# A change to a kernel

A Trainium2 kernel in raw Bass. Each change is traced through the code before it is run; then its result is given, and at the end why.

## The inputs

The reference program's inputs, by name, type and shape:

~~~text
x: float32 [32, 128, 256]
ctx_1024: float32 [32, 128, 256]
L0_attn_past_kv: float32 [16, 16, 16]
L0_attn_W_qkv: float32 [256, 768]
L0_attn_gn_weight: float32 [16]
L0_attn_gn_bias: float32 [16]
L0_xattn_Wq: float32 [256, 256]
L0_xattn_Wk: float32 [256, 256]
L0_xattn_Wv: float32 [256, 256]
L0_xattn_Wo: float32 [256, 256]
L0_xattn_bo: float32 [256]
L0_ffn_router_w: float32 [8, 256]
L0_ffn_w_fc: float32 [8, 256, 1024]
L0_ffn_b_fc: float32 [8, 1024]
L0_ffn_w_proj: float32 [8, 1024, 256]
L0_ffn_b_proj: float32 [8, 256]
~~~

## The kernel

This version passes the check below. Parts that the changes do not touch are left out, as marked.

~~~python
import concourse.bass as bass
from concourse import mybir
from contextlib import ExitStack
import numpy as np
B, T, C = 32, 128, 256
N_TOK = B * T
NH, HD = 16, 16
E, H = 8, 1024
P = 128
NCH = C // P
TW = 32
NT = P // TW
PAIR = TW // HD
HPT = NCH * PAIR
HC = H // P
SLOT = 256
HALVES = SLOT // P
ROW = C + 2
CAP = N_TOK + SLOT
EPS = 1e-5
SCALE = 1.0 / float(np.sqrt(HD))
CROSS = float(NH * HD)
# ... lines 23 to 29 stand in the diff
EARLY = 4
EARLY_SEQ = 27
MOST = 2 * N_TOK // SLOT + E + EARLY
BITS = 10 * P + 2 * TW
SMALL = 2 * P + 33
class At:
    def __init__(self, n):
        self.n, self.r, self.g = n, n % ROUND, n // ROUND
    def exists(self):
        return 0 <= self.n < B
# ... lines 40 to 48 left out
def decoder_kernel(nc, x, turned, kv_blocks, w_qkv, gn_scale, gn_shift, wq_t, wk_t, wv_t, wo_t, bo,
# ... lines 50 to 55 left out
    with ctx:
# ... lines 57 to 68 left out
        bfc_s = sb("bfc_s", [P, E, HC])
# ... lines 70 to 76 left out
        WROW = NCH * H + HC * C
# ... lines 78 to 84 left out
        h_f = [sb(f"h_f{i}", [P, SLOT]) for i in range(2)]
        h_hi = [sb(f"h_hi{i}", [P, SLOT], f32r) for i in range(4)]
        h_lo = [sb(f"h_lo{i}", [P, SLOT], f32r) for i in range(4)]
        xs_hi = sb("xs_hi", [P, NCH, SLOT], f32r)
        xs_lo = sb("xs_lo", [P, NCH, SLOT], f32r)
# ... lines 90 to 160 left out
        l2var = ab("l2var", [P, 1])
        l2rstd = ab("l2rstd", [P, 1])
# ... lines 163 to 177 left out
        w_hi = [w_hi0, sb("w_hi1", [P, WROW], f32r)]
        w_lo = [w_lo0, sb("w_lo1", [P, WROW], f32r)]
# ... lines 180 to 182 left out
        last_nm = sb("last_nm", [P, NLAST, 4])
        last_rs = sb("last_rs", [P, NLAST, 4])
        last_st = sb("last_st", [P, NLAST, 4, 6])
        last_mv = sb("last_mv", [P, NLAST, 4, 2])
        last_ve = sb("last_ve", [P, NLAST, 4])
# ... lines 188 to 195 stand in the diff
            ret_scores ret_decayed ret_done y_sums gn_mean gn_moments gn_chain gn_rstd y_back xb_done y_centred
            ln1_chain ln1_var ln1_rstd x1_done x1_bo_done x1_T x1_T_out qx qx_out
            max_scores att_maxed max_twice max_T max_hi_out max_split max_out att_scores att_exp att_done o_out o_turned
            rden_done att_norm att_back att_back_out att_proj
            ln2_chain ln2_var ln2_rstd x2_done x2_again x2_T x2_T_out logits lg_out
            top_chain gap_done picked ranked rank_read put_chain placed share_chain shared
            tab_chain counts_ready tab_ready raw_split raw_hi w_ready early_padded
            rows_turned rows_in xs_chain xs_ready fc_done h_done h_split
# ... lines 204 to 213 left out
        s_added = [sem(f"rows_added{half}") for half in range(HALVES)]
        s_last = [sem(f"last_loaded{b}") for b in range(NLAST)]
        CONSTS_EXPERT = 2
        EVER = 1
# ... lines 218 to 227 left out
        def run(stage, c, *more):
            if c.exists():
                stage(c, *more)
# ... lines 231 to 240 left out
        def apart(eng):
            eng.sem_inc(s["passed"], 1)
# ... lines 243 to 255 left out
        def _(sp):
# ... lines 257 to 279 left out
            def early_rows(g):
                if g:
                    sp.wait_ge(s["rows_turned"], g + EVER)
                    sp.wait_ge(s["meta_ready"], g + EVER)
# ... lines 284 to 287 left out
            def step(k):
# ... lines 289 to 305 left out
                if k == LEAD - 1:
                    sp.dma_start(bfc_s[:, :, :], b_fc).then_inc(s["consts_expert"], 16)
                    sp.dma_start(bproj_s[:, :, :].rearrange("p e c -> p (e c)"),
                                 b_proj.rearrange("e c -> (e c)").partition_broadcast(P))\
                        .then_inc(s["consts_expert"], 16)
# ... lines 311 to 321 left out
            def expert(e, par, n_slots, before, has_next, has_after):
# ... lines 323 to 328 left out
                with sp.Fori(0, n_slots) as j:
                    sp.wait_ge(s["rows_turned"], before + j + EVER)
                    sp.wait_ge(s["meta_ready"], before + j + EVER)
# ... lines 332 to 354 left out
        def _(pe):
            mm, tr = nc.tensor.matmul, nc.tensor.transpose
# ... lines 357 to 387 left out
            def ret_scores(c):
                pe.wait_ge(s["qk_out"], c.n + 1)
                for k in range(NCH):
                    at = slice(k * PAIR * T, (k + 1) * PAIR * T)
# ... lines 392 to 402 left out
            def ret_values(c):
# ... lines 404 to 412 left out
                for k in range(NCH):
                    at = slice(k * T, (k + 1) * T)
# ... lines 415 to 423 left out
            def gn_mean(c):
                pe.wait_ge(s["y_sums"], c.n + 1)
                mm(ps_y[:, C:C + 2], stat_w, y_sums[:, :], start=True, stop=True).then_inc(s["gn_mean"], 1)
            def y_back(c):
                if not first(c, 1):
                    pe.wait_ge(s["qx_out"], c.n)
# ... lines 430 to 432 left out
            def x1_turn(c):
                pe.wait_ge(s["x1_done"], c.n + 1)
                for k in range(NCH):
                    last = tr(ps_g[:, k * P:(k + 1) * P], x1[:, k * P:(k + 1) * P], ident)
                last.then_inc(s["x1_T"], 1)
            def qx(c):
                pe.wait_ge(s["x1_T_out"], c.n + 1)
                if first(c, 1):
                    pe.wait_ge(s["got_late"], 64)
                for m in range(NCH):
                    for k in range(NCH):
                        last = mm(ps_g[:, m * P:(m + 1) * P], wq_s[:, k, m * P:(m + 1) * P], x1T[:, k, :],
                                  start=(k == 0), stop=(k == NCH - 1))
                last.then_inc(s["qx"], 1)
            def columns(r, b):
                return ps_s[r][:, :].rearrange("p (h s) -> p h s", s=T)[:, :, tile(b)]
            def max_scores(c):
                pe.wait_ge(s["qx_out"], c.n + 1)
                if first(c, 1):
                    pe.wait_ge(s["bits_out"], 1)
                for k in range(NCH):
                    for j in range(PAIR):
                        at = slice((k * PAIR + j) * T, (k * PAIR + j + 1) * T)
                        for r in range(NT):
                            if k == 0 and j == 0:
                                if first(c, 1):
                                    pe.wait_ge(s["ret_decayed"], 4 + r + 1)
                                else:
                                    pe.wait_ge(s["att_exp"], 4 * (c.n - 1) + r + 1)
# ... lines 462 to 470 left out
            def max_turn(c):
                pe.wait_ge(s["max_twice"], c.n + 1)
                if first(c, 1):
                    pe.wait_ge(s["gn_moments"], 2)
                else:
                    pe.wait_ge(s["o_out"], c.n)
                tr(ps_y[:, 0:T], row_max[:, :, :].rearrange("p r i -> p (r i)"), ident).then_inc(s["max_T"], 1)
            def att_scores(c):
                for k in range(NCH):
                    at = slice(k * PAIR * T, (k + 1) * PAIR * T)
# ... lines 481 to 490 left out
                pe.wait_ge(s["max_out"], c.n + 1)
                for r in range(NT):
                    mm(ps_s[r][:, :], ones_f[tile(r), :], max_rows[tile(r), :, :].rearrange("p i t -> p (i t)"),
                       start=False, stop=True).then_inc(s["att_scores"], 1)
            def att_values(c):
                pe.wait_ge(s["att_exp"], 4 * (c.n + 1))
                if c.n + 2 < B:
                    pe.wait_ge(s["gn_moments"], c.n + 3)
                for i in range(HPT):
                    at = slice(i * T, (i + 1) * T)
# ... lines 501 to 505 left out
            def o_turn(c):
                pe.wait_ge(s["o_out"], c.n + 1)
                if not first(c, 1):
                    pe.wait_ge(s["lg_out"], c.n)
                for i in range(HPT):
                    last = tr(ps_f[:, i * P:(i + 1) * P], att_o[:, i, :], ident)
                last.then_inc(s["o_turned"], 1)
            def att_back(c):
                pe.wait_ge(s["att_norm"], c.n + 1)
# ... lines 515 to 518 left out
            def att_proj(c):
                pe.wait_ge(s["att_back_out"], c.n + 1)
# ... lines 521 to 530 left out
            def logits(c):
                pe.wait_ge(s["x2_T_out"], c.n + 1)
                for k in range(NCH):
                    last = mm(ps_f[:, 0:E], x2T[:, k, :], rt_s[:, k, :], start=(k == 0), stop=(k == NCH - 1))
                last.then_inc(s["logits"], 1)
            def rank(c):
                pe.wait_ge(s["picked"], c.n + 1)
                if c.n + 1 < B:
                    pe.wait_ge(s["ln2_chain"], LN2 * (c.n + 1) + 1)
                mm(ps_f[:, 0:E], before_b, hot_b[:, :], start=True, stop=True)
                mm(ps_f[:, E:2 * E], ones_b, hot_b[:, :], start=True, stop=True).then_inc(s["ranked"], 1)
            def idle(n, left=ones_b, right=bits[:, 0:4 * P], to=ps_prep):
                for i in range(n):
                    mm(to[:, :], left, right, start=True, stop=True)
            def step(k):
# ... lines 546 to 551 left out
                run(att_scores, At(k - 2))
                run(ret_values, At(k))
                run(rank, At(k - 4))
                run(prep_kx, At(k + 1))
                run(x2_turn, At(k - 3))
                run(gn_mean, At(k))
                run(y_back, At(k))
                run(max_scores, At(k - 1))
# ... lines 560 to 567 stand in the diff
            pe.wait_ge(s["warm_zeroed"], 1)
            idle(START_IDLE, y_sq[:, 0:TW * 2].bitcast(bf16), y_sq[:, :].bitcast(bf16))
            def turn_rows(g):
# ... lines 571 to 589 stand in the diff
            def proj(g, j, whi, wlo):
                if j == 0:
                    pe.wait_ge(s["y_biased"], HALVES * g + EVER)
                pe.wait_ge(s["h_split"], HC * g + j + 1 + EVER)
                at = NCH * H + j * C
                for half in range(HALVES):
                    cols = slice(half * P, (half + 1) * P)
                    for n, (v, w) in enumerate(((h_hi, whi), (h_lo, whi), (h_hi, wlo))):
                        last = mm(ps_out[half], v[j % 4][:, cols], w[:, at:at + C],
                                  start=(j == 0 and n == 0 and half == 0), stop=(j == HC - 1 and n == 2 and half == HALVES - 1))
                last.then_inc(s["y_done"], 1)
            def slot(g, par, beside=None):
                pe.wait_ge(s["xs_ready"], g + 1)
                for j in range(HC + 3):
                    if j < HC:
                        fc(g, j, w_hi[par], w_lo[par])
                    if j >= 3:
                        proj(g, j - 3, w_hi[par], w_lo[par])
                    if j == 5:
# ... lines 609 to 623 stand in the diff
                if j == 10:
                    logits(At(B - 1))
            def rank_last(j):
# ... lines 627 to 675 stand in the diff
                apart(pe)
                with pe.Fori(0, n_slots) as i:
                    slot(before + i, par)
            experts(expert, slots)
        @block.scalar
        def _(act):
            A = nc.scalar.activation
# ... lines 683 to 709 left out
            def v_out(c):
                act.wait_ge(s["prep_v"], c.n + 1)
                A(own_columns(v_ret), ps_prep[:, 0:C].rearrange("p (g j d) -> p g j d", j=PAIR, d=HD), ACT.Copy)
                A(v_att[c.r][:, :, 0:HD], ps_prep[:, C:2 * C].rearrange("p (h d) -> p h d", d=HD), ACT.Copy)\
                    .then_inc(s["v_out"], 1)
            def y_out(c):
                act.wait_ge(s["ret_done"], c.n + 1)
                A(y_raw[:, :], ps_y[:, 0:C], ACT.Copy, accum_out=y_sums[:, 0:1])
                A(y_sq[:, :], ps_y[:, 0:C], ACT.Square, accum_out=y_sums[:, 1:2]).then_inc(s["y_sums"], 1)
            def x1_T_out(c):
                act.wait_ge(s["x1_T"], c.n + 1)
                A(x1T[:, :, :].rearrange("p k t -> p (k t)"), ps_g, ACT.Copy).then_inc(s["x1_T_out"], 1)
            def qx_out(c):
                act.wait_ge(s["qx"], c.n + 1)
                for j in range(PAIR):
                    last = A(qx_own[c.r % 2][:, :, j, :], ps_g.rearrange("p (k t) -> p k t", k=NCH), ACT.Copy,
                             scale=own_head[j])
                last.then_inc(s["qx_out"], 1)
            def max_hi_out(c):
                act.wait_ge(s["max_T"], c.n + 1)
                A(max_hi[:, :], ps_y[:, 0:T], ACT.Copy).then_inc(s["max_hi_out"], 1)
            def max_out(c):
                act.wait_ge(s["max_split"], c.n + 1)
                for i in range(HPT):
                    last = A(max_rows[:, i, :], max_part[:, :], ACT.Copy, scale=slot_rows[i])
                last.then_inc(s["max_out"], 1)
            def att_exp(c, r):
                act.wait_ge(s["att_scores"], 4 * c.n + r + 1)
                A(att_p[:, r, :], ps_s[r][:, :], ACT.Exp, scale=SCALE).then_inc(s["att_exp"], 1)
            def o_out(c):
                act.wait_ge(s["att_done"], c.n + 1)
                A(att_o[:, :, :].rearrange("p i t -> p (i t)"), ps_y[:, :], ACT.Copy).then_inc(s["o_out"], 1)
            def att_back_out(c):
                act.wait_ge(s["att_back"], c.n + 1)
                A(attT[:, :, :].rearrange("p k t -> p (k t)"), ps_f[:, 0:C], ACT.Copy)\
                    .then_inc(s["att_back_out"], 1)
            def x2_T_out(c):
                act.wait_ge(s["x2_T"], c.n + 1)
                A(x2T[:, :, :].rearrange("p k t -> p (k t)"), ps_f[:, 0:C], ACT.Copy).then_inc(s["x2_T_out"], 1)
            def x2_again(c):
                act.wait_ge(s["x2_done"], c.n + 1)
                A(x2_row[c.r][1][:, 0:C], x2_row[c.r][0][:, 0:C], ACT.Copy).then_inc(s["x2_again"], 1)
            PIECE = WROW // HC
            def split_hi(e, par, j):
                at = slice(j * PIECE, (j + 1) * PIECE)
                if j == 0:
                    act.wait_ge(s_wraw, 32 * (e + 1))
                A(w_hi[par][:, at], w_raw[:, at], ACT.Copy).then_inc(s["raw_hi"], 1)
            def step(k):
# ... lines 759 to 765 left out
                for r in range(2, NT):
                    run(att_exp, At(k - 2), r)
                run(kx_out, At(k + 1))
                if k == -1:
                    for dst, src, done in late_loads:
                        act.dma_start(dst, src).then_inc(s[done], 16)
# ... lines 772 to 780 stand in the diff
                    for j in range(SPLITS):
                        split_hi(0, 0, SPLITS * (k - SPLIT) + j)
            def between():
                act.wait_ge(s["got_mix"], 32)
                A(kvb[:, :, :], kvb_raw, ACT.Copy, scale=CROSS).then_inc(s["kvb_scaled"], 1)
                act.wait_ge(s["cleared"], 1)
            def bits_out():
                A(bits[:, :], bits_f, ACT.Copy).then_inc(s["bits_out"], 1)
# ... lines 789 to 808 stand in the diff
                        beside(j)
                xs_high(g + 1)
            def copies_last(j):
                if j == 3:
                    att_back_out(At(B - 1))
                if j == 6:
# ... lines 815 to 844 stand in the diff
            slot(EARLY - 1, 0, None, lambda j: slots.append(count(act, j)))
            def expert(e, par, n_slots, before, has_next, has_after):
                slot(before, e, (e + 1, 1 - par) if has_next else None)
                if has_after:
# ... lines 849 to 860 left out
        def _(dve):
# ... lines 862 to 868 left out
            def att_max(c, r):
                dve.wait_ge(s["max_scores"], 4 * c.n + r + 1)
                V.reduce_max(row_max[:, r, 0:HPT], ps_s[r][:, :].rearrange("p (h s) -> p h s", s=T), AX.X)\
                    .then_inc(s["att_maxed"], 1)
            def max_twice(c):
                dve.wait_ge(s["att_maxed"], 4 * (c.n + 1))
                V.tensor_copy(row_max[:, :, HPT:2 * HPT], row_max[:, :, 0:HPT]).then_inc(s["max_twice"], 1)
            def max_split(c):
                dve.wait_ge(s["max_hi_out"], c.n + 1)
                V.scalar_tensor_tensor(out=max_part[:, :], in0=max_hi[:, :].bitcast(f32), scalar=low_rows,
                                       in1=ps_y[:, 0:T], op0=ALU.mult, op1=ALU.subtract).then_inc(s["max_split"], 1)
            def gn_moments(c):
                dve.wait_ge(s["gn_mean"], c.n + 1)
                V.tensor_copy(gm[:, :], ps_y[:, C:C + 2]).then_inc(s["gn_moments"], 1)
            def gn_centre(c):
# ... lines 884 to 887 left out
                V.scalar_tensor_tensor(out=y_c[:, :], in0=ps_g, scalar=gm[:, 0:1], in1=gnw[:, :],
                                       op0=ALU.subtract, op1=ALU.mult).then_inc(s["y_centred"], 1)
# ... lines 890 to 897 left out
            def ln1_sum(c):
                dve.wait_ge(s["ln1_chain"], LN1 * c.n + 2)
                apart(dve)
                V.bn_aggr(l1mv[:, :], l1st[:, :]).then_inc(s["ln1_chain"], 1)
                dve.wait_ge(s["ln1_chain"], LN1 * c.n + 3)
                V.tensor_scalar(l1var[:, :], l1mv[:, 1:2], EPS, None, ALU.add).then_inc(s["ln1_var"], 1)
            def ln1_norm(c):
                dve.wait_ge(s["ln1_rstd"], c.n + 1)
                if not first(c, 1):
                    dve.wait_ge(s["x1_bo_done"], c.n)
                V.tensor_scalar(x1[:, :], x1_pre[:, :], l1mv[:, 0:1], l1rstd[:, 0:1], ALU.subtract, ALU.mult)\
                    .then_inc(s["x1_done"], 1)
            def att_norm(c):
                dve.wait_ge(s["o_turned"], c.n + 1)
                o = ps_f[:, :].rearrange("p (i r d) -> p i r d", i=HPT, r=NT)
                V.reciprocal(rden[:, :, :], o[:, :, :, HD]).then_inc(s["rden_done"], 1)
                dve.wait_ge(s["rden_done"], c.n + 1)
                V.tensor_tensor(att_n[:, :, :, :], o[:, :, :, 0:HD],
                                rden[:, :, :].unsqueeze(3).to_broadcast([P, HPT, NT, HD]), ALU.mult)\
                    .then_inc(s["att_norm"], 1)
            def ln2_stats(c):
# ... lines 919 to 924 left out
                V.tensor_scalar(l2var[:, :], l2mv[:, 1:2], EPS, None, ALU.add).then_inc(s["ln2_var"], 1)
            def ln2_norm(c):
                dve.wait_ge(s["ln2_rstd"], c.n + 1)
                if not first(c, 4):
                    dve.wait_ge(s_sent[c.r], 32 * c.g)
                    dve.wait_ge(s_total[c.r], 16 * c.g)
                V.tensor_scalar(x2_row[c.r][0][:, 0:C], x2_pre[:, :], l2mv[:, 0:1], l2rstd[:, 0:1],
                                ALU.subtract, ALU.mult).then_inc(s["x2_done"], 1)
            def lg_out(c):
                dve.wait_ge(s["logits"], c.n + 1)
                V.tensor_copy(lg[:, :], ps_f[:, 0:E]).then_inc(s["lg_out"], 1)
            def pick(c):
                dve.wait_ge(s["lg_out"], c.n + 1)
# ... lines 938 to 942 left out
                V.tensor_tensor(gap[:, :], top[:, 1:2], top[:, 0:1], ALU.subtract).then_inc(s["gap_done"], 1)
# ... lines 944 to 947 left out
                V.tensor_tensor(hot_b[:, :], hot[:, 0, :], hot[:, 1, :], ALU.add).then_inc(s["picked"], 1)
            def put(c):
                ch = Chain(dve, s["put_chain"], PUT * c.n)
                dve.wait_ge(s["ranked"], c.n + 1)
                ch.link(V.tensor_tensor(place[:, :], ps_f[:, 0:E], filled[:, :], ALU.add))
                V.tensor_tensor(filled[:, :], ps_f[:, E:2 * E], filled[:, :], ALU.add).then_inc(s["rank_read"], 1)
                ch.link(V.tensor_tensor(place2[:, :, :], hot[:, :, :],
                                        place[:, :].unsqueeze(1).to_broadcast([P, 2, E]), ALU.mult))
                ch.link(V.reduce_sum(pos_f[:, :], place2[:, :, :], AX.X))
                ch.link(V.tensor_copy(pos[c.r][:, :], pos_f[:, :]))
                dve.sem_inc(s["placed"], 1)
                if c.n == EARLY_SEQ - 1:
                    V.tensor_scalar(filled[:, 0:1], filled[:, 0:1], float(EARLY * SLOT), None, ALU.max)
            PIECE = WROW // HC
            def last_hi(e, par):
                at = slice((HC - 1) * PIECE, HC * PIECE)
                dve.wait_ge(s["raw_hi"], HC * (e + 1) - 1)
                V.tensor_copy(w_hi[par][:, at], w_raw[:, at]).then_inc(s["raw_hi"], 1)
            def split_lo(e, par, j):
                at = slice(j * PIECE, (j + 1) * PIECE)
                dve.wait_ge(s["raw_hi"], HC * e + j + 1)
                last = V.tensor_tensor(w_lo[par][:, at], w_raw[:, at], w_hi[par][:, at].bitcast(f32),
                                       ALU.subtract)
                last.then_inc(s["w_ready"], 1)
                if j == HC - 1:
                    dve.wait_ge(s["w_ready"], HC * (e + 1))
                    dve.sem_inc(s["raw_split"], 1)
            def step(k):
                for r in range(NT):
                    run(ret_decay, At(k), r)
                run(ln2_stats, At(k - 3))
                run(pick, At(k - 4))
                run(ln2_norm, At(k - 3))
                run(put, At(k - 4))
# ... lines 982 to 995 stand in the diff
            V.memset(gelu_warm[:, :], 0.0)
            V.memset(y_sq[:, :], 0.0).then_inc(s["warm_zeroed"], 1)
            V.memset(v_ret[:, :, :], 0.0)
            for i in range(4):
# ... lines 1000 to 1009 left out
            V.tensor_copy(tok[:, :], lane).then_inc(s["zeroed"], 1)
            dve.wait_ge(s["zeroed"], 1)
            def take_rows(g):
                dve.wait_ge(s_rows, 16 * (g + 1))
# ... lines 1014 to 1020 stand in the diff
                ch = Chain(dve, s["tab_chain"], 0)
                row = tab_f
                V.memset(row[0:1, 3, :], 1.0)
                ch.link(V.tensor_tensor(row[0:1, 2, :], filled[0:1, :], region[0:1, :], ALU.subtract))
                V.tensor_copy(tab_i[0:1, 2, :], row[0:1, 2, :]).then_inc(s["counts_ready"], 1)
                ch.link(V.tensor_scalar(row[0:1, 0, :], row[0:1, 2, :], float(SLOT - 1), None, ALU.add))
# ... lines 1027 to 1030 left out
                ch.link(V.tensor_scalar(row[0:1, 0, :], row[0:1, 0, :], 1.0, None, ALU.max))
                ch.link(V.tensor_tensor_scan(row[0:1, 1, :], row[0:1, 3, :], row[0:1, 0, :], float(EARLY),
                                             ALU.mult, ALU.add))
                ch.link(V.tensor_copy(row[0:1, 3, 0:1], row[0:1, 1, E - 1:E]))
                ch.link(V.tensor_scalar(row[0:1, 3, 1:2], row[0:1, 1, E - 1:E], 16.0, None, ALU.mult))
# ... lines 1036 to 1048 stand in the diff
                        last_hi(*split_to)
                    if split_to:
# ... lines 1051 to 1056 stand in the diff
                take_rows(g + 1)
                dve.wait_ge(s["y_done"], HC * (g + 1))
                for half in range(HALVES):
                    V.tensor_tensor(y_b[:, half, :], ps_out[half], bproj_s[:, e, :], ALU.add)\
                        .then_inc(s["y_biased"], 1)
                for half in range(HALVES):
                    dve.wait_ge(s_added[half], 16 * (g + EVER))
                    apart(dve)
                V.tensor_copy(meta_i[:, :], meta[:, :, 1])
                dve.wait_ge(s["y_biased"], HALVES * (g + 1) + EVER)
                for half in range(HALVES):
# ... lines 1068 to 1084 stand in the diff
                    pick(At(B - 1))
                if j == 2:
                    put(At(B - 1))
# ... lines 1088 to 1117 stand in the diff
            slot(EARLY - 1, 0, None, lambda j: slots.append(count(dve, j)))
            def expert(e, par, n_slots, before, has_next, has_after):
                slot(before, e, (e + 1, 1 - par) if has_next else None)
                with dve.If(n_slots > 1):
                    with dve.Fori(1, n_slots) as i:
                        slot(before + i, e)
# ... lines 1124 to 1135 left out
            def last_norm(b):
# ... lines 1137 to 1140 left out
                V.tensor_scalar(last_out[b][:, 0, :], last_in[b][:, 0, :], last_mv[:, b, 0, 0:1],
                                last_rs[:, b, 0:1], ALU.subtract, ALU.mult).then_inc(s["last_dve"], 1)
# ... lines 1143 to 1148 left out
        def _(pool):
            G = nc.gpsimd
            def xb_(c):
# ... lines 1152 to 1154 left out
                G.tensor_tensor(xb[:, :], x_t[c.r][:, :], gnb[:, :], ALU.add).then_inc(s["xb_done"], 1)
# ... lines 1156 to 1163 left out
            def shares(c):
# ... lines 1165 to 1173 left out
                G.tensor_tensor(tok[:, :], tok[:, :], t_c, ALU.add).then_inc(s["shared"], 1)
                pool.wait_ge(s["shared"], c.n + 1)
            def rstd(c, out_ap, var_ap, wait, done):
                pool.wait_ge(s[wait], c.n + 1)
                G.tensor_tensor(out_ap, var_ap, half_neg[:, 0:1], ALU.pow).then_inc(s[done], 1)
            def x1_bo_(c):
# ... lines 1180 to 1182 left out
                G.tensor_tensor(x1_bo[c.r][:, :], x1[:, :], bo_s[:, :], ALU.add).then_inc(s["x1_bo_done"], 1)
            def send(c):
                pool.wait_ge(s["placed"], c.n + 1)
                apart(pool)
                pool.wait_ge(s["x2_again"], c.n + 1)
                apart(pool)
                for k in range(2):
                    G.indirect_dma_start(sent_flat, bass.IndirectOffsetOnAxis(pos[c.r][:, k:k + 1], 0),
                                         x2_row[c.r][k][:, :], None).then_inc(s_sent[c.r], 16)
            def add(g, before):
                for half in range(HALVES):
                    pool.wait_ge(s["y_weighted"], HALVES * g + half + 1)
                    apart(pool)
                    pool.wait_ge(s_added[1 - half], 16 * (before + EVER))
                    apart(pool)
                    G.indirect_dma_start(total, bass.IndirectOffsetOnAxis(meta_i[:, half:half + 1], 0),
                                         y_w[:, half, :], None, compute_op=ALU.add)\
                        .then_inc(s_added[half], 16)
            def drain():
                rstd(At(B - 3), l2rstd[:, :], l2var[:, :], "ln2_var", "ln2_rstd")
                shares(At(B - 4))
                send(At(B - 4))
                shares(At(B - 3))
# ... lines 1206 to 1219 stand in the diff
                    add(g, 0)
            def step(k):
# ... lines 1222 to 1229 stand in the diff
            pool.wait_ge(s["got_small"], 16)
            pool.wait_ge(s["got_late"], 64)
            pool.wait_ge(s["zeroed"], 1)
            pool.wait_ge(s["early_padded"], 16 * EARLY)
            for half in range(HALVES):
                G.dma_start(total[N_TOK + half * P:N_TOK + (half + 1) * P, :], pad_row[:, half, 0:C])\
                    .then_inc(s_added[half], 16 * EVER)
# ... lines 1237 to 1250 left out
def shape_constants():
# ... lines 1252 to 1272 left out
    for half in range(HALVES):
# ... lines 1274 to 1278 left out
    for b in range(NT):
        at = slice((2 + b) * P, (3 + b) * P)
        bits[:, at] = (p[None, :] == TW * b + q[:, None]) & (q[:, None] < TW - 1)
        bits[q == TW - 1, at] = p < TW * b
        at = slice((6 + b) * P, (7 + b) * P)
# ... lines 1284 to 1286 left out
    at = slice(10 * P, 10 * P + TW)
    bits[:, at] = np.where((c[None, :] > q[:, None]) | (q[:, None] == TW - 1), NEG, 0.0)
    at = slice(10 * P + TW, 10 * P + 2 * TW)
    bits[:, at] = np.where((c[None, :] < q[:, None]) | (q[:, None] == 0), NEG, 0.0)
    return decay, small, bits
def kernel(**inputs):
# ... lines 1293 to 1297 left out
    for h in range(NH):
        at = h * HD % P
# ... lines 1300 to 1325 left out
~~~

## The check

Each version is built for the chip and then run in the instruction-level simulator with its race detector on. The run must end, and the outputs must be finite and agree with the reference within bounds. A version can fail by a data race, a semaphore race, a deadlock, NaN or inf, wrong values, a read of memory that it has not written, or a refusal by the build. The simulator fills memory that was never written with NaN and refuses most reads of bytes that still belong to an earlier tile. The race detector takes semaphore waits and drains, with what follows from them, as order. Queue order serves between TensorE's matmuls and transposes, except in the row-tile case below; on another engine it does not order a compute instruction's write after an earlier compute instruction's read, whatever the distance. It also counts as data races, when nothing orders them, two engines on one PSUM bank and 32-partition quadrant, reads included; two matmuls from different row tiles of one tiling mode into one bank and quadrant; and two Pool instructions in which different Q7 cores both read or both write the same 16 partitions, the cores being counted from each operand's start partition. A wait on an engine's compute instruction covers its earlier compute instructions. Most reads of SBUF or PSUM bytes last written under another tensor's name are refused, padding included.

## Change 1, to the kernel above

~~~diff
--- before.py
+++ after.py
@@ -23,7 +23,7 @@
 NEG = -1.0e30
 LEAD = 8
 ROUND = 4
-SPLIT = B - 11
+SPLIT = B - 12
 SPLITS = 1
 START_IDLE = 9
 DRAIN_IDLE = 3
@@ -188,8 +188,12 @@
         bank = [ctx.enter_context(nc.psum_tensor(f"bank{i}", [P, 512], f32)) for i in range(8)]
         ps_s, (ps_prep, ps_y, bank_g, ps_f) = bank[0:NT], bank[NT:8]
         ps_g = bank_g[:, 0:C]
-        ps_h = bank[0:4]
-        ps_xs = ps_prep
+        def ps_h(g, j):
+            if isinstance(g, int) and g == 0:
+                return ps_prep[:, 0:SLOT]
+            return bank[j % 4][:, 0:SLOT]
+        def ps_xs(g):
+            return ps_y if isinstance(g, int) and g == 1 else ps_prep
         ps_out = [bank_g[:, half * C:(half + 1) * C] for half in range(HALVES)]
         names = """got_small got_wqk got_wk got_wv got_decay got_mix got_gn got_late consts_expert warm_zeroed kvb_scaled bits_out zeroed cleared_first cleared
             prep_qk qk_out prep_v v_out prep_kx kx_out
@@ -560,8 +564,9 @@
                 run(att_values, At(k - 2))
                 run(prep_qk, At(k + 1))
                 run(logits, At(k - 3))
-                run(max_turn, At(k - 1))
-                run(o_turn, At(k - 2))
+                if k < B - 1:
+                    run(max_turn, At(k - 1))
+                    run(o_turn, At(k - 2))
             def between():
                 pe.wait_ge(s["got_small"], 16)
                 pe.wait_ge(s["cleared"], 1)
@@ -571,19 +576,24 @@
                 pe.wait_ge(s_rows, 16 * (g + 1))
                 for k in range(NCH):
                     for half in range(HALVES):
-                        last = tr(ps_xs[:, k * SLOT + half * P:k * SLOT + (half + 1) * P],
+                        last = tr(ps_xs(g)[:, k * SLOT + half * P:k * SLOT + (half + 1) * P],
                                   rows[:, half, k * P:(k + 1) * P], ident)
                 last.then_inc(s["rows_turned"], 1)
             def fc(g, j, whi, wlo):
-                if j >= 4:
+                if isinstance(g, int) and g == 0:
+                    if j >= 1:
+                        pe.wait_ge(s["h_done"], j + EVER)
+                elif j >= 4:
                     pe.wait_ge(s["h_done"], HC * g + j - 3 + EVER)
                 else:
                     pe.wait_ge(s["h_done"], HC * g + EVER)
+                if isinstance(g, int) and g == 1 and j < NT:
+                    pe.wait_ge(s["att_exp"], 4 * (B - 1) + j + 1)
                 n = 0
                 for k in range(NCH):
                     at = k * H + j * P
                     for w, v in ((whi, xs_hi), (whi, xs_lo), (wlo, xs_hi)):
-                        last = mm(ps_h[j % 4][:, 0:SLOT], w[:, at:at + P], v[:, k, :],
+                        last = mm(ps_h(g, j), w[:, at:at + P], v[:, k, :],
                                   start=(n == 0), stop=(n == 3 * NCH - 1))
                         n += 1
                 last.then_inc(s["fc_done"], 1)
@@ -609,15 +619,21 @@
                         turn_rows(g + 1)
                     if beside:
                         beside(j)
+            def fc0(j):
+                if j == 0:
+                    pe.wait_ge(s["w_ready"], HC)
+                    pe.wait_ge(s["xs_ready"], 1)
+                fc(0, j, w_hi[0], w_lo[0])
+            def proj0(j):
+                proj(0, j, w_hi[0], w_lo[0])
             def rank_out(j):
-                if j == 0:
-                    logits(At(B - 2))
                 if j == 1:
                     o_turn(At(B - 1))
                 if j == 3:
                     att_back(At(B - 1))
                 if j == 4:
                     att_proj(At(B - 1))
+                if j == 6:
                     rank(At(B - 2))
                 if j == 8:
                     x2_turn(At(B - 1))
@@ -627,49 +643,62 @@
                 if j == 3:
                     rank(At(B - 1))
             def drain():
-                idle(DRAIN_IDLE)
+                x1_turn(At(B - 1))
+                pe.wait_ge(s["v_out"], B)
+                pe.sem_inc(s["rows_turned"], EVER)
+                turn_rows(0)
+                max_turn(At(B - 2))
+                o_turn(At(B - 3))
+                qx(At(B - 1))
                 att_back(At(B - 3))
-                x1_turn(At(B - 1))
-                idle(DRAIN_IDLE)
                 att_proj(At(B - 3))
-                qx(At(B - 1))
+                fc0(0)
                 att_scores(At(B - 2))
                 rank(At(B - 4))
                 x2_turn(At(B - 3))
                 max_scores(At(B - 1))
                 logits(At(B - 3))
-                pe.sem_inc(s["rows_turned"], EVER)
-                turn_rows(0)
                 att_values(At(B - 2))
+                fc0(1)
                 max_turn(At(B - 1))
                 pe.wait_ge(s["qx_out"], B)
-                idle(DRAIN_IDLE, to=bank_g)
+                proj0(0)
+                fc0(2)
                 o_turn(At(B - 2))
-                idle(DRAIN_IDLE, to=bank_g)
+                proj0(1)
+                fc0(3)
                 att_back(At(B - 2))
-                idle(DRAIN_IDLE, to=bank_g)
+                proj0(2)
+                fc0(4)
+                att_scores(At(B - 1))
                 att_proj(At(B - 2))
-                att_scores(At(B - 1))
+                proj0(3)
+                fc0(5)
                 rank(At(B - 3))
-                idle(DRAIN_IDLE, to=bank_g)
+                proj0(4)
+                fc0(6)
                 x2_turn(At(B - 2))
-                idle(DRAIN_IDLE, to=bank_g)
+                proj0(5)
+                fc0(7)
+                logits(At(B - 2))
+                pe.wait_ge(s["max_split"], B)
+                turn_rows(1)
+                proj0(6)
+                proj0(7)
+                pe.wait_ge(s["xs_ready"], 2)
                 att_values(At(B - 1))
             steps(step, between)
-            pe.wait_ge(s["v_out"], B)
             drain()
-            pe.wait_ge(s["w_ready"], HC)
-            pe.wait_ge(s["att_exp"], 4 * B)
-            slot(0, 0, rank_out)
-            slot(1, 0, rank_last)
+            slot(1, 0, rank_out)
+            slot(2, 0, rank_last)
             slots = []
             def count_next(j):
                 if j == 3:
                     pe.wait_ge(s["tab_ready"], 1)
                 if j >= 3:
                     slots.append(count(pe, j - 3))
-            slot(2, 0, count_next)
-            for g in range(3, EARLY):
+            slot(3, 0, count_next)
+            for g in range(4, EARLY):
                 slot(g, 0)
             def expert(e, par, n_slots, before, has_next, has_after):
                 pe.wait_ge(s["w_ready"], HC * (e + 1))
@@ -772,9 +801,10 @@
                 run(x2_T_out, At(k - 3))
                 run(o_out, At(k - 2))
                 run(qk_out, At(k + 1))
-                run(max_hi_out, At(k - 1))
-                run(max_out, At(k - 1))
-                run(x2_again, At(k - 3))
+                if k < B - 1:
+                    run(max_hi_out, At(k - 1))
+                    run(max_out, At(k - 1))
+                    run(x2_again, At(k - 3))
                 if k == 0:
                     bits_out()
                 if SPLIT <= k < SPLIT + HC // SPLITS:
@@ -789,20 +819,22 @@
             def xs_high(g):
                 act.wait_ge(s["rows_turned"], g + 1 + EVER)
                 apart(act)
-                A(xs_hi[:, :, :].rearrange("p k t -> p (k t)"), ps_xs[:, :], ACT.Copy).then_inc(s["xs_chain"], 1)
+                A(xs_hi[:, :, :].rearrange("p k t -> p (k t)"), ps_xs(g)[:, :], ACT.Copy).then_inc(s["xs_chain"], 1)
+            def hidden(g, e, j):
+                act.wait_ge(s["fc_done"], HC * g + j + 1)
+                apart(act)
+                bias = bfc_s[:, e, j:j + 1]
+                A(h_hi[j % 4][:, :], ps_h(g, j), ACT.Gelu_apprx_tanh, bias=bias)
+                if j >= 2:
+                    act.wait_ge(s["h_split"], HC * g + j - 1 + EVER)
+                else:
+                    act.wait_ge(s["h_split"], HC * g + EVER)
+                apart(act)
+                A(h_f[j % 2][:, :], ps_h(g, j), ACT.Gelu_apprx_tanh, bias=bias)\
+                    .then_inc(s["h_done"], 1)
             def slot(g, e, split_to=None, beside=None):
                 for j in range(HC):
-                    act.wait_ge(s["fc_done"], HC * g + j + 1)
-                    apart(act)
-                    bias = bfc_s[:, e, j:j + 1]
-                    A(h_hi[j % 4][:, :], ps_h[j % 4][:, 0:SLOT], ACT.Gelu_apprx_tanh, bias=bias)
-                    if j >= 2:
-                        act.wait_ge(s["h_split"], HC * g + j - 1 + EVER)
-                    else:
-                        act.wait_ge(s["h_split"], HC * g + EVER)
-                    apart(act)
-                    A(h_f[j % 2][:, :], ps_h[j % 4][:, 0:SLOT], ACT.Gelu_apprx_tanh, bias=bias)\
-                        .then_inc(s["h_done"], 1)
+                    hidden(g, e, j)
                     if split_to and j < HC - 1:
                         split_hi(*split_to, j)
                     if beside:
@@ -815,30 +847,42 @@
                     x2_T_out(At(B - 1))
                     x2_again(At(B - 1))
             def drain():
+                x1_T_out(At(B - 1))
+                xs_high(0)
+                max_hi_out(At(B - 2))
+                max_out(At(B - 2))
+                qx_out(At(B - 1))
                 att_back_out(At(B - 3))
-                x1_T_out(At(B - 1))
-                qx_out(At(B - 1))
+                x2_again(At(B - 4))
                 for r in range(NT):
                     att_exp(At(B - 2), r)
                 x2_T_out(At(B - 3))
+                act.wait_ge(s["consts_expert"], 16 * CONSTS_EXPERT)
+                act.sem_inc(s["h_done"], EVER)
+                hidden(0, 0, 0)
                 o_out(At(B - 2))
-                xs_high(0)
+                hidden(0, 0, 1)
                 max_hi_out(At(B - 1))
+                hidden(0, 0, 2)
                 max_out(At(B - 1))
+                hidden(0, 0, 3)
+                att_back_out(At(B - 2))
+                hidden(0, 0, 4)
                 x2_again(At(B - 3))
-                att_back_out(At(B - 2))
+                hidden(0, 0, 5)
+                hidden(0, 0, 6)
+                x2_T_out(At(B - 2))
+                hidden(0, 0, 7)
+                xs_high(1)
                 for r in range(NT):
                     att_exp(At(B - 1), r)
-                x2_T_out(At(B - 2))
+                x2_again(At(B - 2))
                 o_out(At(B - 1))
-                x2_again(At(B - 2))
             act.wait_ge(s["got_small"], 16)
             steps(step, between)
             drain()
-            act.wait_ge(s["consts_expert"], 16 * CONSTS_EXPERT)
-            act.sem_inc(s["h_done"], EVER)
-            slot(0, 0, None, copies_last)
-            for g in range(1, EARLY - 1):
+            slot(1, 0, None, copies_last)
+            for g in range(2, EARLY - 1):
                 slot(g, 0)
             act.wait_ge(s["tab_ready"], 1)
             slots = []
@@ -982,14 +1026,15 @@
                 run(gn_moments, At(k))
                 run(gn_centre, At(k))
                 run(ln1_stats, At(k))
-                for r in range(NT):
-                    run(att_max, At(k - 1), r)
-                run(max_twice, At(k - 1))
-                run(ln1_sum, At(k))
-                run(lg_out, At(k - 3))
-                run(max_split, At(k - 1))
-                run(att_norm, At(k - 2))
-                run(ln1_norm, At(k))
+                if k < B - 1:
+                    for r in range(NT):
+                        run(att_max, At(k - 1), r)
+                    run(max_twice, At(k - 1))
+                    run(ln1_sum, At(k))
+                    run(lg_out, At(k - 3))
+                    run(max_split, At(k - 1))
+                    run(att_norm, At(k - 2))
+                    run(ln1_norm, At(k))
                 if SPLIT <= k < SPLIT + HC // SPLITS:
                     for j in range(SPLITS):
                         split_lo(0, 0, SPLITS * (k - SPLIT) + j)
@@ -1014,7 +1059,7 @@
                 V.tensor_copy(meta_next[:, :, :], rows[:, :, C:ROW]).then_inc(s["meta_ready"], 1)
             def split_rows(g):
                 dve.wait_ge(s["xs_chain"], g + 1)
-                V.tensor_tensor(xs_lo[:, :, :].rearrange("p k t -> p (k t)"), ps_xs[:, :],
+                V.tensor_tensor(xs_lo[:, :, :].rearrange("p k t -> p (k t)"), ps_xs(g)[:, :],
                                 xs_hi[:, :, :].bitcast(f32).rearrange("p k t -> p (k t)"), ALU.subtract)\
                     .then_inc(s["xs_ready"], 1)
             def table():
@@ -1036,13 +1081,15 @@
                 ch.link(V.tensor_tensor(row[0:1, 1, :], row[0:1, 1, :], row[0:1, 0, :], ALU.subtract))
                 ch.link(V.tensor_copy(tab_i[0:1, 0:2, :], row[0:1, 0:2, :]))
                 V.tensor_copy(tab_i[0:1, 3, :], row[0:1, 3, :]).then_inc(s["tab_ready"], 1)
+            def hidden_low(g, j):
+                dve.wait_ge(s["h_done"], HC * g + j + 1 + EVER)
+                if j >= 4:
+                    dve.wait_ge(s["y_done"], HC * g + j - 3)
+                V.tensor_tensor(h_lo[j % 4][:, :], h_f[j % 2][:, :], h_hi[j % 4][:, :].bitcast(f32),
+                                ALU.subtract).then_inc(s["h_split"], 1)
             def slot(g, e, split_to=None, beside=None):
                 for j in range(HC):
-                    dve.wait_ge(s["h_done"], HC * g + j + 1 + EVER)
-                    if j >= 4:
-                        dve.wait_ge(s["y_done"], HC * g + j - 3)
-                    V.tensor_tensor(h_lo[j % 4][:, :], h_f[j % 2][:, :], h_hi[j % 4][:, :].bitcast(f32),
-                                    ALU.subtract).then_inc(s["h_split"], 1)
+                    hidden_low(g, j)
                     if j == HC - 1:
                         split_rows(g + 1)
                     if split_to and j == HC - 1:
@@ -1051,6 +1098,8 @@
                         split_lo(*split_to, j)
                     if beside:
                         beside(j)
+                add_rows(g, e)
+            def add_rows(g, e):
                 dve.wait_ge(s["meta_ready"], g + 1 + EVER)
                 V.tensor_copy(meta[:, :, :], meta_next[:, :, :]).then_inc(s["y_chain"], 1)
                 dve.wait_ge(s["y_chain"], g + 1)
@@ -1068,17 +1117,14 @@
                     V.tensor_scalar(y_w[:, half, :], y_b[:, half, :], meta[:, half, 0:1], None, ALU.mult)\
                         .then_inc(s["y_weighted"], 1)
             def last_norms(j):
-                if j == 0:
-                    lg_out(At(B - 2))
                 if j == 1:
                     att_norm(At(B - 1))
-                if j == 2:
-                    pick(At(B - 2))
                 if j == 4:
                     ln2_stats(At(B - 1))
-                    put(At(B - 2))
                 if j == 5:
                     ln2_norm(At(B - 1))
+                if j == 6:
+                    put(At(B - 2))
             def last_places(j):
                 if j == 0:
                     lg_out(At(B - 1))
@@ -1088,30 +1134,51 @@
                 if j == 3:
                     table()
             def drain():
+                ln1_sum(At(B - 1))
+                att_max(At(B - 2), 0)
+                ln1_norm(At(B - 1))
+                for r in range(1, NT):
+                    att_max(At(B - 2), r)
+                max_twice(At(B - 2))
+                lg_out(At(B - 4))
+                for name in ("meta_ready", "h_split", "y_biased"):
+                    dve.sem_inc(s[name], EVER)
+                take_rows(0)
+                split_rows(0)
+                max_split(At(B - 2))
+                att_norm(At(B - 3))
+                pick(At(B - 4))
                 ln2_stats(At(B - 3))
-                pick(At(B - 4))
+                put(At(B - 4))
                 ln2_norm(At(B - 3))
-                put(At(B - 4))
                 for r in range(NT):
                     att_max(At(B - 1), r)
                 max_twice(At(B - 1))
                 lg_out(At(B - 3))
+                hidden_low(0, 0)
                 max_split(At(B - 1))
+                hidden_low(0, 1)
                 att_norm(At(B - 2))
-                for name in ("meta_ready", "h_split", "y_biased"):
-                    dve.sem_inc(s[name], EVER)
-                take_rows(0)
-                split_rows(0)
                 pick(At(B - 3))
+                hidden_low(0, 2)
+                hidden_low(0, 3)
                 ln2_stats(At(B - 2))
+                hidden_low(0, 4)
+                ln2_norm(At(B - 2))
+                hidden_low(0, 5)
                 put(At(B - 3))
-                ln2_norm(At(B - 2))
+                hidden_low(0, 6)
+                lg_out(At(B - 2))
+                hidden_low(0, 7)
+                split_rows(1)
+                pick(At(B - 2))
+                add_rows(0, 0)
             steps(step)
+            dve.wait_ge(s["consts_expert"], 16 * CONSTS_EXPERT)
             drain()
-            dve.wait_ge(s["consts_expert"], 16 * CONSTS_EXPERT)
-            slot(0, 0, None, last_norms)
-            slot(1, 0, None, last_places)
-            for g in range(2, EARLY - 1):
+            slot(1, 0, None, last_norms)
+            slot(2, 0, None, last_places)
+            for g in range(3, EARLY - 1):
                 slot(g, 0)
             dve.wait_ge(s["tab_ready"], 1)
             slots = []
@@ -1206,14 +1273,14 @@
                 rstd(At(B - 2), l2rstd[:, :], l2var[:, :], "ln2_var", "ln2_rstd")
                 send(At(B - 3))
                 shares(At(B - 2))
-                rstd(At(B - 1), l2rstd[:, :], l2var[:, :], "ln2_var", "ln2_rstd")
-                send(At(B - 2))
                 for r in range(4):
                     pool.wait_ge(s_total[r], 16 * len(range(r, EARLY_SEQ, 4)))
                 add(0, 0)
+                rstd(At(B - 1), l2rstd[:, :], l2var[:, :], "ln2_var", "ln2_rstd")
+                send(At(B - 2))
+                add(1, 0)
                 shares(At(B - 1))
                 send(At(B - 1))
-                add(1, 0)
                 pool.wait_ge(s["tab_ready"], 1)
                 slots.extend(count(pool, e) for e in range(E))
                 for g in range(2, EARLY):
@@ -1222,8 +1289,11 @@
                 run(xb_, At(k))
                 run(rstd, At(k - 3), l2rstd[:, :], l2var[:, :], "ln2_var", "ln2_rstd")
                 run(gn_rstd, At(k))
-                run(shares, At(k - 4))
+                if k < B - 1:
+                    run(shares, At(k - 4))
                 run(rstd, At(k), l1rstd[:, :], l1var[:, :], "ln1_var", "ln1_rstd")
+                if k == B - 1:
+                    run(shares, At(k - 4))
                 run(x1_bo_, At(k))
                 run(send, At(k - 4))
             pool.wait_ge(s["got_gn"], 32)
~~~

### Trace

1. The diff, in order.
 - `SPLIT` 21→20: expert 0's weight split runs in steps 20..27.
 - `ps_h(g, j)` is `ps_prep` for slot 0, else bank `j % 4`. `ps_xs(g)` is `ps_y` for slot 1, else `ps_prep`.
 - PE step 31 drops `max_turn(30)` and `o_turn(29)`. `fc` gets slot 0 and slot 1 waits. `drain` loses its idles and runs slot 0 among the last sequences. Slots 1, 2, 3 take the old callbacks.
 - ACT: `hidden` is factored out; three stages of step 31 move to the drain.
 - DVE: `hidden_low` and `add_rows` are factored out; the step 31 tail moves to the drain; `consts_expert` is awaited first.
 - Pool: `add(0, 0)` and `add(1, 0)` move earlier; step 31's `shares` follows the ln1 `rstd`.

2. Is any step-31 stage lost? PE: `max_turn(30)`, `o_turn(29)` reappear. ACT: `max_hi_out(30)`, `max_out(30)`, `x2_again(28)` reappear. DVE: `att_max(30)`, `max_twice(30)`, `ln1_sum(31)`, `lg_out(28)`, `max_split(30)`, `att_norm(29)`, `ln1_norm(31)` reappear. Counts stay whole.

3. Drain head. DVE `ln1_norm(31)` needs `ln1_rstd` 32. Pool's ln1 `rstd` now precedes its `shares(27)`, and DVE issued `ln1_sum(31)` first. PE `x1_turn(31)` follows, then `v_out` 32 and `turn_rows(0)`. The old `v_out` wait guarded the same bank before the old idles. ACT `x1_T_out(31)`, then `xs_high(0)` at `rows_turned` 2; DVE `split_rows(0)` at `xs_chain` 1. PE `max_turn(30)` needs `max_twice` 31, issued before `take_rows(0)`, and `o_out` 30 from the step. `o_turn(29)` needs `lg_out` 29, issued before `take_rows(0)`. No cycle there.

4. PE `att_back(29)` needs `att_norm(29)`, after `max_split(30)`. ACT `att_back_out(29)` follows `qx_out(31)`, whose `qx(31)` PE issues before `att_back(29)`. `fc0(0)` waits `xs_ready` 1, so both reads of `ps_prep` have ended before it is overwritten. `rank(28)` needs pick(28) and the first ln2 link of 29; DVE has both before `put(28)`. `put` now precedes `ln2_norm(29)`; nothing in `put(28)` needs that norm.

5. Slot 0, first trips. ACT raises `h_done` to 1, then `hidden(0,0,0)` needs `fc_done` 1 and `h_split` 1. `fc0(1)` waits `h_done` 2. That covers both GELU reads of the sole `ps_prep` buffer, since the increment is on the second. `proj0(0)` needs `h_split` 2: DVE `hidden_low(0,0)` follows `lg_out(29)`, whose logits PE issued earlier. `bank_g` is last read by `qx_out(31)`, and `pe.wait_ge(s["qx_out"], B)` stands before `proj0(0)`.

6. Middle trips. `hidden(0,0,2)` needs `h_split` 2. `max_out(31)` needs `max_split(31)`, which needs `max_hi_out(31)`, after `hidden(0,0,1)`; PE issued `max_turn(31)` after `fc0(1)`. `fc0(4)` waits `h_done` 5. `att_scores(31)` waits `max_out` 32, which ACT issues before `hidden(0,0,3)`. `att_proj(30)` needs `att_back_out(30)`, after `hidden(0,0,3)`: available.

7. Does `h_hi[0]` at j=4 overwrite what `proj0(0)` still reads? `fc_done` 5 comes from `fc0(4)`, issued after `proj0(2)`; a wait on it covers those reads. `hidden_low(0,4)` waits `y_done` 1 for `h_lo[0]`. For j=7, `fc0(7)` follows `proj0(5)`, past the needed `proj0(3)`. The rings hold.

8. Last trips. `rank(29)` needs ln2 link 1 of 30, before `hidden_low(0,4)`. `x2_turn(30)` needs `ln2_norm(30)`, which follows `hidden_low(0,4)`; if it also waits for `put(29)`, that needs `hidden_low(0,5)`, hence `h_done` 7 from `fc0(5)`, already issued. `fc0(7)` needs `hidden` 6, placed before `x2_T_out(30)`. `proj0(7)` needs `h_split` 9, after `lg_out(30)`, whose logits precede it on PE. Every queue advances.

9. `ps_y` as slot 1's staging. `turn_rows(1)` stands behind `max_split` 32; its chain covers `max_hi_out(31)`, and `max_turn(31)` had waited `o_out(30)`. `att_values(31)` stands behind `xs_ready` 2, so both staged reads are over. `xs_hi` is rewritten only after `rows_turned` 3, issued after `fc0(7)`; the same chain covers `xs_lo`.

10. Banks 0..3 in slot 1: the removed `att_exp` 128 wait is replaced by `4 * (B - 1) + j + 1`, or 125..128, before each first `fc`. The Trainium skill says two engines on one bank and quadrant collide, reads included; ACT's last read is covered, and DVE's maxima were awaited through `max_twice` 32. In slot 1 `turn_rows(2)` reuses `ps_prep`; `fc(1,0)` waited `h_done` 9, past the last GELU of slot 0.

11. `add_rows(0,0)` needs `y_done` 8 and row load 1. The visible `early_rows` waits are `rows_turned` 2 and `meta_ready` 2, both met by slot 0's staging. Then Pool `add(0,0)` precedes `rstd(31)`; DVE issues `add_rows` before slot 1's `ln2_norm(31)`, so no cycle arises. The 27 earlier totals remain awaited before adding. `add_rows(1)` waits `s_added` 32, met by `add(0,0)`; `add(1,0)` comes before `shares(31)`, while `pick(31)` is later on DVE in slot 2.

12. Slot 1 callbacks: PE `rank(30)` at j=6 needs `ln2_stats(31)` at DVE j=4, fed by `att_proj(31)` at PE j=4. DVE `put(30)` at j=6 needs that rank. ACT at j=6 waits for `x2_turn(31)` at PE j=8; `proj(1,5)` before it needs `hidden_low(1,5)`, whose GELU is already issued. It advances. In slot 2 `table` precedes the `tab_ready` waits of slot 3.

13. Same-engine rewrites on DVE. `pick(30)` rewrites `hot` read by `put(29)`: it waits `lg_out` 31, whose instruction follows that put. `pick(29)` and `pick(28)` have the same shape. `x2_pre` for 30 is rewritten after `att_proj(30)`, issued after `x2_turn(29)` had waited `x2_done`. `row_max` for 31 follows `max_scores(31)`, issued after `max_turn(30)`. All ordered.

14. Unprinted: SP's drain and its order of `early_rows` against the stores of `total`. If a store of sequence 31 preceded row load 1, PE would block before `att_values(31)`. The printed lines do not show that order, nor any aliasing of `y_b`. The earlier split keeps its waits `32 * (e + 1)` and `raw_hi`.

15. Weighing: no fault follows from the printed lines. The riskiest new access is `turn_rows(1)` writing `ps_y` between two attention uses. `pe.wait_ge(s["max_split"], B)` closes its entry, and `pe.wait_ge(s["xs_ready"], 2)` closes its exit. The residual risk is a deadlock through the unseen SP order. The forecast is a pass.

Verdict before the run: it passes the check (chance of passing: 70 in 100).

### Result

The version passed the check.

## Why change 1 passed

A near version deadlocked:

~~~text
DeadlockException: Deadlock detected!
simulate(): machine quiescent with 35 timeline(s) still parked — deadlock:
  core 0 I-10113: parked on SemWait { wait: SyncWait { sync_type: semaphore, id: 187, ant_name: Some("fc_done"), wait_mode: sem_ge_imm, wait_value: Some(6), wait_reg: None }, receive_overhead_ns: 4 }
  core 0 I-14360: parked on SemWait { wait: SyncWait { sync_type: semaphore, id: 170, ant_name: Some("ranked"), wait_mode: sem_ge_imm, wait_value: Some(30), wait_reg: None }, receive_overhead_ns: 7 }
[cut]
~~~

From that version to this one:

~~~diff
--- before.py
+++ after.py
@@ -632,7 +632,8 @@
                 if j == 3:
                     att_back(At(B - 1))
-                    rank(At(B - 2))
                 if j == 4:
                     att_proj(At(B - 1))
+                if j == 6:
+                    rank(At(B - 2))
                 if j == 8:
                     x2_turn(At(B - 1))
@@ -1119,10 +1120,10 @@
                 if j == 1:
                     att_norm(At(B - 1))
-                if j == 2:
-                    put(At(B - 2))
                 if j == 4:
                     ln2_stats(At(B - 1))
                 if j == 5:
                     ln2_norm(At(B - 1))
+                if j == 6:
+                    put(At(B - 2))
             def last_places(j):
                 if j == 0:
@@ -1161,5 +1162,4 @@
                 pick(At(B - 3))
                 hidden_low(0, 2)
-                put(At(B - 3))
                 hidden_low(0, 3)
                 ln2_stats(At(B - 2))
@@ -1167,4 +1167,5 @@
                 ln2_norm(At(B - 2))
                 hidden_low(0, 5)
+                put(At(B - 3))
                 hidden_low(0, 6)
                 lg_out(At(B - 2))
@@ -1276,6 +1277,6 @@
                     pool.wait_ge(s_total[r], 16 * len(range(r, EARLY_SEQ, 4)))
                 add(0, 0)
+                rstd(At(B - 1), l2rstd[:, :], l2var[:, :], "ln2_var", "ln2_rstd")
                 send(At(B - 2))
-                rstd(At(B - 1), l2rstd[:, :], l2var[:, :], "ln2_var", "ln2_rstd")
                 add(1, 0)
                 shares(At(B - 1))
~~~

DVE and PE each run in program order, so a wait must not stand ahead of the work that leads to its own increment. That rule decides the case, and it comes from the code.

The tightest place is slot 0. `proj0(3)` needs `h_split` 5, that is `hidden_low(0, 3)`. `rank(At(B - 3))`, which brings `ranked` to 30, stands on PE after `proj0(3)` and `fc0(5)`.

The near version put `put(At(B - 3))` before `hidden_low(0, 3)`. Its message shows a wait for `ranked` 30, which is that `put`, and one for `fc_done` 6, which is `hidden(0, 0, 5)`. The PE wait is cut; PE cannot have passed `proj0(3)`, since `hidden_low(0, 3)` lay behind that `put`. `rank(At(B - 3))` would have blocked too, as `ln2_stats(At(B - 2))` also stood behind the `put`. Here `put` follows `hidden_low(0, 5)`, which needs `h_done` 7, hence `fc0(5)`. `rank` then needs only `pick(At(B - 3))` and the first link of `ln2_stats(At(B - 2))`, both ahead on DVE.

A cycle of that last kind lay in slot 1 too (not run): `put(At(B - 2))` at j == 2 needs a rank that waits for the first link of `ln2_stats(At(B - 1))`, at j == 4. Now both rank and put stand at j == 6. Since `ln2_norm(At(B - 1))` at j == 5 then precedes the put, Pool's `rstd(At(B - 1), ...)` must precede `send(At(B - 2))`, and it does.

On a chip. No chip run of this version is shown, and a pass in the simulator leaves that open.

The trace in hindsight. The forecast was right.

Steps 8 and 12 decided it: step 8 places `put(29)` behind `hidden_low(0,5)` with `fc0(5)` already issued, and step 12 orders `ln2_stats(31)`, `rank(30)` and `put(30)`. Step 8 tests put against `fc0(5)` but does not name the tightest edge, `proj0(3)` at `h_split` 5. Step 11 has `add(0,0)` before `rstd(31)` but does not test `rstd(31)` against `send(30)`. Step 15 called `ps_y` riskiest, while the near run broke on put and rank.

Step 14 left SP's drain order and the place of `y_b` open; the pass settles both for this check. Step 8's "if it also waits for `put(29)`" and step 13's `x2_done` rest on left-out lines.

To carry over. When stages are interleaved by hand across in-order engine queues, take each moved wait and follow its increment back through the other queue: every instruction ahead of the increment must be free of work queued behind that wait.
